# A change to a kernel

A Trainium2 kernel in raw Bass. Each change is traced through the code before it is run; then its result is given, and at the end why.

## The inputs

From the reference program:

~~~python
kernel_name = 'mk_seq_preln_d2_jaxref_r8_7814f9'
~~~

The reference program's inputs, by name, type and shape:

~~~text
L0_attn_x: float32 [8, 512, 128]
L0_attn_w: float32 [384, 128]
L0_attn_w_out: float32 [128, 128]
L0_ffn_router_w: float32 [8, 128]
L0_ffn_w1: float32 [8, 128, 512]
L0_ffn_b1: float32 [8, 512]
L0_ffn_w2: float32 [8, 512, 128]
L0_ffn_b2: float32 [8, 128]
L1_attn_w_attn: float32 [128, 144]
L1_attn_w_proj: float32 [128, 128]
L1_ffn_w_freq_real: float32 [128, 128]
L1_ffn_w_freq_imag: float32 [128, 128]
L1_ffn_bias: float32 [128]
~~~

## The kernel

This version passes the check below. Parts that the changes do not touch are left out, as marked.

~~~python
from collections import namedtuple
from contextlib import ExitStack
import concourse.bass as bass
from concourse import mybir
F32 = mybir.dt.float32
BF16 = mybir.dt.bfloat16
U32 = mybir.dt.uint32
I32 = mybir.dt.int32
ALU = mybir.AluOpType
ACT = mybir.ActivationFunctionType
AX = mybir.AxisListType
P = 128
HEADS = 16
# ... lines 14 to 16 left out
PARTS = 3
class Signal:
    START = 1
    def __init__(self, sem, per, step=1):
        self.sem, self.per, self.step = sem, per, step
    def at(self, turn, nth):
        return turn * (self.per * self.step) + (nth * self.step + self.START)
    def total(self, raised):
        return raised + self.START
def build(nc, x_in, w_qkv, w_out, router_w, w1, b1, w2, b2, w_attn, w_proj, wf_re, wf_im, f_bias,
          consts, out, layout):
    B, T, D = x_in.shape
    E, _, H = w1.shape
    NT = T // P
    L = D // HEADS
    CAP = max(1, int(T * 2.0 / E) + 1)
    HC = H // P
    SCALE = float(L) ** -0.5
# ... lines 35 to 41 stand in the diff
        def sb(name, shape, dt=F32):
            return ctx.enter_context(nc.sbuf_tensor(name, shape, dt))
        made = []
# ... lines 45 to 47 left out
        def psum(name, banks):
            return ctx.enter_context(nc.psum_tensor(name, [P, 512 * banks], F32))
        bank = {i: psum(f"bank{i}", 1) for i in (0, 1, 2, 7)}
        wide, wide2 = psum("wide", 2), psum("wide2", 2)
        bank[5], bank[6] = wide2[:, 0:512], wide2[:, 512:1024]
        x_sb = sb("x_sb", [P, B, NT, D])
        cst = sb("cst", [P, layout["width"]])
        def const(name):
            a, n = layout[name]
            return cst[:, a:a + n]
# ... lines 58 to 66 left out
        b2_raw = sb("b2_raw", [E, D])
        b2T = sb("b2T", [P, E])
        lg = sb("lg", [P, B, NT, E])
        preset = sb("preset", [P, 16])
        wo_sb = sb("wo_sb", [P, D])
        r_raw = sb("r_raw", [E, D])
        w1_sb = sb("w1_sb", [P, E, H])
        w2_sb = sb("w2_sb", [P, E, HC, D])
        b1_raw = sb("b1_raw", [E * HC, P])
        b1T = sb("b1T", [P, E * HC])
        b2rep = sb("b2rep", [P, E, D])
        wa_sb = sb("wa_sb", [P, D + 2 * L])
        wp_sb = sb("wp_sb", [P, D])
        wf_sb = sb("wf_sb", [P, 2, D])
        fb_sb = sb("fb_sb", [P, D])
        a12 = sb("a12", [P, 2, D])
# ... lines 83 to 89 stand in the diff
        sd = sb("sd", [P, B, NT])
        rstd = sb("rstd", [P, B, NT])
        shift1 = sb("shift1", [P, B, NT])
        xln = sb("xln", [P, NT, D])
        xT = sb("xT", [P, T])
# ... lines 95 to 101 left out
        def scratch(name, shape, dt=F32):
            return stage[0].enter_context(nc.sbuf_tensor(name, shape, dt))
# ... lines 104 to 106 left out
        s_c = signal("consts_loaded", 1, 16)
# ... lines 108 to 112 left out
        s_zero = signal("unused_rows_zeroed")
# ... lines 114 to 123 left out
        def x_loads(sp, i):
            for b in range(i * B // 2, (i + 1) * B // 2):
                sp.dma_start(x_sb[:, b], x_in[b].rearrange("(k p) d -> p k d", p=P)).then_inc(s_x[i].sem, 16)
        def prep_sync(sp):
            x_loads(sp, 0)
            sp.dma_start(cst[:, :], consts).then_inc(s_c.sem, 16)
# ... lines 130 to 134 left out
            ):
                sp.dma_start(dst, src).then_inc(s_we.sem, 16)
            sp.dma_start(b2rep[:, :, :], b2.rearrange("(a e) d -> a e d", a=1).broadcast_to([P, E, D])).then_inc(s_we.sem, 16)
# ... lines 138 to 151 left out
        def prep_pe(pe):
            pe.wait_ge(s_started, LIN)
            pe.wait_ge(s_c.sem, s_c.total(16))
# ... lines 155 to 165 left out
            nc.tensor.matmul(bank[2][:, D:2 * D], re, dft_ns, start=False, stop=True).then_inc(s_prep_t.sem, 1)
            pe.wait_ge(s_prep_v.sem, s_prep_v.total(4))
            nc.tensor.matmul(bank[5][:, 0:D], a12[:, 0, :], dft_c, start=True, stop=False)
            nc.tensor.matmul(bank[5][:, 0:D], a12[:, 1, :], dft_ns, start=False, stop=True).then_inc(s_prep_t.sem, 1)
            pe.wait_ge(s_prep_v.sem, s_prep_v.total(6))
            nc.tensor.matmul(bank[7][:, 0:E], center, rT, start=True, stop=True).then_inc(s_prep_t.sem, 1)
        def prep_pe_logits(pe):
            pe.wait_ge(s_prep_v.sem, s_prep_v.total(8))
            nc.tensor.matmul(bank[7][:, E:2 * E], woT[:, :], rTc[:, :], start=True, stop=True).then_inc(s_prep_t.sem, 1)
        def prep_dve(dve):
            dve.wait_ge(s_c.sem, s_c.total(16))
            nc.vector.tensor_copy(ident_bf[:, :], ident).then_inc(s_idb.sem, 1)
            dve.wait_ge(s_prep_t.sem, s_prep_t.total(1))
            nc.vector.tensor_copy(wqT[:, 0:3 * D], bank[0][:, 0:3 * D]).then_inc(s_prep_v.sem, 1)
            nc.vector.tensor_copy(rT, bank[1][:, 0:E]).then_inc(s_prep_v.sem, 1)
            nc.vector.tensor_copy(b1T[:, :], bank[1][:, 64:64 + E * HC]).then_inc(s_prep_v.sem, 1)
            nc.vector.tensor_copy(a12[:, :, :].rearrange("p a d -> p (a d)"),
                                  bank[2][:, 0:2 * D]).then_inc(s_prep_v.sem, 1)
            nc.vector.tensor_copy(woT[:, :], bank[2][:, 2 * D:3 * D]).then_inc(s_prep_v.sem, 1)
            nc.vector.tensor_copy(b2T[:, :], bank[1][:, E:2 * E]).then_inc(s_prep_v.sem, 1)
            dve.wait_ge(s_prep_t.sem, s_prep_t.total(2))
            nc.vector.tensor_scalar(m_sb[:, :], bank[5][:, 0:D], 1.0 / D, None, ALU.mult).then_inc(s_prep_v.sem, 1)
            dve.wait_ge(s_prep_t.sem, s_prep_t.total(3))
            nc.vector.tensor_copy(rTc[:, :], bank[7][:, 0:E]).then_inc(s_prep_v.sem, 1)
        def prep_dve_logits(dve):
            dve.wait_ge(s_prep_t.sem, s_prep_t.total(4))
            nc.vector.tensor_copy(wor[:, :], bank[7][:, E:2 * E]).then_inc(s_prep_v.sem, 1)
# ... lines 193 to 264 left out
        def dve_lin_qmax(dve, b, par):
            dve.wait_ge(a_qv.sem, a_qv.at(b, NT))
            dve.wait_ge(a_qc.sem, a_qc.at(b, 0))
            nc.vector.tensor_reduce(qmax[:, :].rearrange("p (k h) -> p k h", h=HEADS), queries(par), AX.X, ALU.max).then_inc(a_qmax.sem, 1)
# ... lines 269 to 281 left out
        def dve_lin_prod(dve, b, k):
# ... lines 283 to 285 left out
            nc.vector.tensor_tensor(
                prod[:, k % 2, :].rearrange("p (h m l) -> p h m l", l=L, m=L),
                wide[:, :].rearrange("p (h m l) -> p h m l", l=L, m=L),
                qs[:, k, :].rearrange("p (h l) -> p h l", l=L).unsqueeze(2).broadcast_to([P, HEADS, L, L]), ALU.mult).then_inc(a_prod.sem, 1)
        def dve_lin_reduce(dve, b, k):
# ... lines 291 to 293 left out
            nc.vector.tensor_reduce(
                y_in[:, k, :], prod[:, k % 2, :].rearrange("p (hm l) -> p hm l", l=L), AX.X, ALU.add).then_inc(a_red.sem, 1)
        def dve_lin_state(dve, b):
            dve.wait_ge(a_stp.sem, a_stp.at(b, 1))
            dve.wait_ge(a_yTp.sem, a_yTp.at(b, 0))
            nc.vector.tensor_tensor(state[:, :, :], psS[:, 0:(NT - 1) * D].rearrange("p (k d) -> p k d", d=D),
                                    blockdiag.unsqueeze(1).broadcast_to([P, NT - 1, D]), ALU.mult).then_inc(a_st.sem, 1)
# ... lines 301 to 311 left out
        def dve_lin_turn(dve, b, par, tail=True, front=True):
# ... lines 313 to 352 left out
        def act_lin_xT(act, b):
            act.wait_ge(a_xTp.sem, a_xTp.at(b, 1))
            act.wait_ge(a_qkv.sem, a_qkv.at(b, 0))
            nc.scalar.activation(xT[:, :], psT[:, :], ACT.Copy).then_inc(a_xT.sem, 1)
        def act_lin_kx_qv(act, b, par, k, first=False):
# ... lines 358 to 365 left out
            nc.scalar.activation(qv[:, par, k, :], psq[:, D:3 * D + E], ACT.Copy).then_inc(a_qv.sem, 1)
# ... lines 367 to 370 left out
        def act_lin_qsT(act, b):
            act.wait_ge(a_qsTp.sem, a_qsTp.at(b, 1))
            act.wait_ge(a_yTp.sem, a_yTp.at(b, 0))
            nc.scalar.activation(tT[:, 0:(NT - 1) * P], psT[:, 0:(NT - 1) * P], ACT.Copy).then_inc(a_qsT.sem, 1)
        def act_lin_yT(act, b):
            act.wait_ge(a_yTp.sem, a_yTp.at(b, 1))
            act.wait_ge(a_lgp.sem, a_lgp.at(b, 0))
            nc.scalar.activation(yT[:, :], psY[:, :], ACT.Copy).then_inc(a_yT.sem, 1)
        def act_lin_turn(act, b, par, tail=True, front=True, ahead=True):
# ... lines 380 to 410 left out
        def pool_lin_shift(pool, b, par):
# ... lines 412 to 414 left out
            nc.gpsimd.tensor_tensor(q_sh[:, :, :].rearrange("p k (h l) -> p k h l", l=L), queries(par),
                                    qmax[:, :].rearrange("p (k h) -> p k h", h=HEADS).unsqueeze(3)
                                    .broadcast_to([P, NT, HEADS, L]), ALU.subtract).then_inc(a_qc.sem, 1)
        def pool_lin_logits(pool, b, par):
            pool.wait_ge(a_qv.sem, a_qv.at(b, NT))
            waits_end(pool)
            nc.gpsimd.tensor_tensor(lg[:, b], qv[:, par, :, 2 * D:2 * D + E],
                                    sd[:, b, :].unsqueeze(2).broadcast_to([P, NT, E]), ALU.mult).then_inc(a_lr.sem, 1)
# ... lines 423 to 427 left out
        def pool_lin_outer(pool, b, par, k, first=False):
# ... lines 429 to 440 left out
        def pool_lin_turn(pool, b, par, front=True):
# ... lines 442 to 477 left out
        def pe_lin_key_sums(pe, b, par, first=False):
# ... lines 479 to 534 left out
        def pe_lin_turn(pe, b, par, tail=True, front=True):
# ... lines 536 to 607 left out
        def route_dve(dve):
            nc.vector.scalar_tensor_tensor(out=shift1[:, :, :], in0=mv[:, :, :, 0], scalar=-1.0, in1=rstd[:, :, :],
                                           op0=ALU.mult, op1=ALU.mult).then_inc(s_shift.sem, 1)
            rows = lg[:, :, :, :].rearrange("p b k e -> p (b k) e")
# ... lines 612 to 616 left out
            nc.vector.tensor_reduce(rmax[:, :], rows, AX.X, ALU.max).then_inc(r_soft.sem, 1)
            dve.wait_ge(r_soft.sem, r_soft.total(MAX))
            nc.vector.tensor_tensor(rows, rows, spread(rmax[:, :]), ALU.subtract).then_inc(r_soft.sem, 1)
            dve.wait_ge(r_exp.sem, r_exp.total(1))
            nc.vector.tensor_reduce(rmax[:, :], rows, AX.X, ALU.add).then_inc(r_soft.sem, 1)
# ... lines 622 to 624 left out
            for j in range(NT // 2):
                nc.vector.tensor_tensor(sc[:, j].rearrange("p a b e -> p b a e"), lg[:, :, j::NT // 2, :],
                                        rmax[:, :].rearrange("p (b k) -> p b k", k=NT)[:, :, j::NT // 2].unsqueeze(3)
                                        .broadcast_to([P, B, 2, E]), ALU.mult).then_inc(r_soft.sem, 1)
# ... lines 629 to 685 left out
        def route_pool(pool):
            pool.wait_ge(a_x.sem, a_x.total(B))
            nc.gpsimd.iota(tokens[:, :], [[1, T]], base=0, channel_multiplier=0).then_inc(r_tok.sem, 1)
# ... lines 689 to 716 left out
        def route_sync(sp):
            for b in range(B):
                sp.wait_ge(r_xln.sem, r_xln.total((b + 1) * NT))
                sp.dma_start(of_sequence(xln_dram, b), rx[:, b]).then_inc(r_xd, 16)
        G = B // 2
        BY_PE = (5, 6, 7)
# ... lines 723 to 744 left out
        place = scratch("place", [P, len(BY_PE), T])
# ... lines 746 to 762 left out
        def moe_sync(sp):
            for b in BY_DMA:
                sp.wait_ge(a_x.sem, a_x.total(B))
                sp.dma_start(of_sequence(x_dram, b), x_sb[:, b]).then_inc(m_xw, 16)
            for b in BY_DMA:
                sp.wait_ge(m_sc[b], 16 * E)
                sp.dma_start(x_sb[:, b], of_sequence(x_dram, b)).then_inc(m_back[b], 16)
# ... lines 770 to 806 left out
        def dve_moe_gated(dve, e, half):
# ... lines 808 to 818 left out
            nc.vector.tensor_tensor(yg[:, e % 2, seqs, :], psYe[half][:, :].rearrange("p (b d) -> p b d", d=D),
                                    b2rep[:, e, :].unsqueeze(1).broadcast_to([P, G, D]), ALU.add).then_inc(m_yb, 1)
            dve.wait_ge(m_yb, 2 * e + half + 1)
            nc.vector.tensor_tensor(yg[:, e % 2, seqs, :], yg[:, e % 2, seqs, :],
                                    gate[:, seqs, e].unsqueeze(2).broadcast_to([P, G, D]), ALU.mult).then_inc(m_y, 1)
# ... lines 824 to 835 left out
        def dve_moe_last(dve, stage_no):
# ... lines 837 to 840 left out
            elif stage_no == LAST_HIDDEN:
                nc.vector.tensor_tensor(
                    hl_in[:, :, :, :].rearrange("p e c b -> p (e c) b"),
                    side[:, 0:E * HC * B].rearrange("p (n b) -> p n b", b=B),
                    b1T[:, :].unsqueeze(2).broadcast_to([P, E * HC, B]), ALU.add).then_inc(m_taken, 1)
            elif stage_no == LAST_OUTPUT:
                nc.vector.tensor_tensor(ylT[:, :, :].rearrange("p b e -> p e b"),
                                        side[:, 0:BE].rearrange("p (e b) -> p e b", b=B),
                                        b2T[:, :].unsqueeze(2).broadcast_to([P, E, B]), ALU.add).then_inc(m_taken, 1)
# ... lines 850 to 858 left out
        def dve_moe_stats(dve, n):
            if SEQ[n] in BY_PE:
                dve.wait_ge(m_taken, fill_no["scatter", E - 1, SEQ[n]])
            else:
                dve.wait_ge(m_done, BY_DMA.index(SEQ[n]) + 1)
# ... lines 864 to 919 left out
        def pe_moe_scatter(pe, e, b):
            pe.wait_ge(m_y, 2 * e + b // G + 1)
            pe.wait_ge(m_pl, len(BY_PE) * e + BY_PE.index(b) + 1)
# ... lines 923 to 993 left out
                pe_moe_scatter(pe, E - 1, b)
        Q = lambda name, per=1, step=1: signal("mqa_" + name, per, step)
# ... lines 996 to 1012 stand in the diff
        q_mTp, q_mT, q_mrow = Q("max_T_psum"), Q("max_T"), Q("shift_rows", 1, 16)
        NX = NQ * NT * 2
        slots_of = [[(h, 1) for h in range(4)] if step % NT < 2 else [(0, 2), (2, 2)] for step in range(NQ * NT)]
        first_slot = [sum(map(len, slots_of[:step])) for step in range(NQ * NT + 1)]
        NS = first_slot[-1]
        assert NS % 3 == 0
        q_sp, q_p, q_pc = Q("scores_psum", NS), Q("exp", NS), Q("exp_causal", NX)
        q_av, q_o = Q("values_summed", NQ * NT), Q("o", NQ)
        q_oTp, q_rd, q_y = Q("o_back_psum", NT), Q("sum_inverse", NT), Q("y", NT)
        q_yTp, q_yT, q_prp, q_x = Q("yT_psum"), Q("yT"), Q("projected_psum"), Q("x_updated")
        new_stage()
        wq2 = scratch("wq2", [P, D])
        kv2 = scratch("kv2", [P, NT, 2 * L])
        kp = scratch("kp", [P, PARTS, NT, L], BF16)
        k_rest = scratch("k_rest", [P, NT, L])
# ... lines 1028 to 1035 stand in the diff
        pexp = scratch("pexp", [P, 4, 2, T])
        oT = scratch("oT", [P, 2, NQ, T])
        rd = scratch("rd", [P, 2, HEADS])
        y2 = scratch("y2", [P, NT, D])
        y2T = scratch("y2T", [P, T])
        mask_qk = scratch("mask_qk", [P, T])
# ... lines 1042 to 1048 stand in the diff
        STEPS = NQ * NT
# ... lines 1050 to 1056 stand in the diff
        LAST_TAIL = Tail({(0, "C"): 0, (1, "B"): 1, (2, "A"): 2, (2, "D"): 3}, {(0, "D"): 0, (1, "C"): 1, (2, "B"): 2, (3, "A"): 3},
# ... lines 1058 to 1065 stand in the diff
            spots = "CD" if s == SHIFT_STEP else "BDAC"
            usable = (2, 6)
            if RESIDUAL_STEP < s < STEPS - 1:
                usable += (1,)
# ... lines 1070 to 1076 stand in the diff
                    unit_bank.append(i)
                    unit_before.append(last_in.get(i, -1))
                    last_in[i] = u
                at_unit += n
        assert at_unit == NM and AHEAD == max_in[0, "A"].start
        LAST_IN_BANK = last_in
        LAST_AHEAD = max(u for u in range(AHEAD) if unit_bank[u] == 1)
        FIRST_LATE = max_in[KT_STEP + 1, "A"].start
        AFTER_TAIL = max_in[RESIDUAL_STEP + 1, "A"].start
        LAST_BEFORE_XT = max(u for u in range(FIRST_LATE) if unit_bank[u] == 0)
        IN_LAST_TURN = B - 1
        SQRT_STEP = LAST_TAIL.stats[0]
        FILTER_AT = {s: j for j, s in enumerate((8, 9, 10, 12, 13, 14, 15))}
        assert len(FILTER_AT) == IN_LAST_TURN
        psFT, psFY = bank[0], (bank[2], bank[6])
        def dve_var_eps(dve, norm, lo, hi):
            dve.wait_ge(norm.mv.sem, norm.mv.total(hi))
            if norm is ln4:
                dve.wait_ge(q_xln.sem, q_xln.at(B, 0))
            nc.vector.tensor_scalar(sd[:, lo:hi, :], mv[:, lo:hi, :, 1], EPS, None, ALU.add).then_inc(ln_ve.sem, 1)
        def dve_inverse(dve, lo, hi, nth):
            dve.wait_ge(ln_sd.sem, ln_sd.total(nth))
            nc.vector.reciprocal(rstd[:, lo:hi, :], sd[:, lo:hi, :]).then_inc(ln_rstd.sem, 1)
            dve.wait_ge(ln_rstd.sem, ln_rstd.total(nth))
        def act_std(act, lo, hi, nth, preset=True):
# ... lines 1102 to 1104 left out
            nc.scalar.activation(sd[:, lo:hi, :], sd[:, lo:hi, :], ACT.Sqrt).then_inc(ln_sd.sem, 1)
# ... lines 1106 to 1119 left out
        def act_filter_xT(act, j):
# ... lines 1121 to 1123 left out
            nc.scalar.activation(fxT[:, j % 2, :], psFT[:, :], ACT.Copy).then_inc(f_xT.sem, 1)
# ... lines 1125 to 1131 left out
        def pe_filter_product(pe, j):
# ... lines 1133 to 1135 left out
            else:
                pe.wait_ge(q_mx.sem, q_mx.at(B, 0))
            for k in range(NT):
                ins = nc.tensor.matmul(psFY[j % 2][:, k * D:(k + 1) * D], fxT[:, j % 2, k * P:(k + 1) * P], m_sb[:, :],
# ... lines 1140 to 1146 stand in the diff
                if n:
                    engine.wait_ge(sig.sem, sig.at(b, n))
                if n % 2 == 0:
                    on.tensor_copy(part, whole if n == 0 else rest).then_inc(sig.sem, 1)
                else:
                    on.tensor_tensor(rest, whole if n == 1 else rest, part, ALU.subtract).then_inc(sig.sem, 1)
        def dve_q_parts(dve, b, ops):
            split(dve, nc.vector, q_qpart, b, psA[:, :], q_rest[:, :], [qp[:, n] for n in range(PARTS)], ops)
        def pool_q_parts(pool, b, ops):
            split(pool, nc.gpsimd, q_qpart, b, psA[:, :], q_rest[:, :], [qp[:, n] for n in range(PARTS)], ops)
        def pool_k_parts(pool, b):
            pool.wait_ge(q_kv.sem, q_kv.at(b, 1))
            pool.wait_ge(q_kx.sem, q_kx.at(b, 0))
            split(pool, nc.gpsimd, q_kpart, b, kv2[:, :, 0:L], k_rest[:, :, :], [kp[:, n] for n in range(PARTS)])
# ... lines 1161 to 1178 stand in the diff
                w = P * (k + 1)
                if n == 0:
                    dve.wait_ge(q_mpart.sem, q_mpart.at(b, 0))
                dve.wait_ge(q_smp.sem, q_smp.at(b, n + 1))
                if n >= 4:
                    dve.wait_ge(q_mx.sem, q_mx.at(b, n - 3))
                elif b:
                    dve.wait_ge(q_mx.sem, q_mx.at(b - 1, NM - 3 + n))
                for hh in range(nh):
                    at = slice(hh * w, hh * w + w)
                    ins = nc.vector.tensor_tensor_reduce(
                        out=masked[:, n % 4, at], in0=bank_of(n)[:, at], in1=mask_qk[:, T - w:T], scale=1.0, scalar=LEAST,
                        op0=ALU.add, op1=ALU.max, accum_out=mx[:, k, h + hh:h + hh + 1])
                ins.then_inc(q_mx.sem, 1)
        bank_in_turn = lambda n: bank[unit_bank[n]]
        bank_at_start = lambda n: psM4[n % len(psM4)]
        def dve_shift(dve, b):
            dve.wait_ge(q_mx.sem, q_mx.at(b, NM))
            dve.wait_ge(q_mTp.sem, q_mTp.at(b, 0))
            split(dve, nc.vector, q_mpart, b, mx[:, :, :], mx[:, :, :], [mp[:, :, n, :] for n in range(PARTS)])
        def dve_shift_T(dve, b):
            dve.wait_ge(q_mTp.sem, q_mTp.at(b, 1))
            dve.wait_ge(q_mrow.sem, q_mrow.at(b, 0))
            nc.vector.tensor_copy(mT[:, :], psA[:, :].bitcast(BF16)[0:PARTS * HEADS, 0:T]).then_inc(q_mT.sem, 1)
        def dve_divide(dve, b, k):
            dve.wait_ge(q_oTp.sem, q_oTp.at(b, k + 1))
            ps = psT[:, :].rearrange("p (h c) -> p h c", c=32)
            nc.vector.reciprocal(rd[:, k % 2, :], ps[:, :, L]).then_inc(q_rd.sem, 1)
# ... lines 1207 to 1240 left out
        def mqa_dve(dve):
# ... lines 1242 to 1249 left out
            nc.vector.tensor_copy(wq2[:, :].rearrange("p (a l h) -> p a l h", a=2, l=L),
                                  wa_sb[:, 0:D].rearrange("p (a h l) -> p a l h", a=2, l=L)).then_inc(q_init.sem, 1)
            dve_moe_add(dve, last_scatter(SEQ[2]), SEQ[2])
            dve_moe_stats(dve, 2)
            dve_moe_stats(dve, 3)
            dve_moe_add_rest(dve, SEQ[4])
            dve_moe_stats(dve, 4)
# ... lines 1257 to 1264 stand in the diff
            for n in range(5, B):
                dve_moe_add_rest(dve, SEQ[n])
                dve_moe_stats(dve, n)
            dve_var_eps(dve, ln3, 2, B)
            dve_max(dve, 0, range(PER_QUAD), bank_at_start)
            dve_inverse(dve, 2, B, 4)
            dve_ln3_shift(dve, 2, B)
            dve_max(dve, 0, range(PER_QUAD, 2 * PER_QUAD), bank_at_start)
            dve_q_parts(dve, 1, range(1, 5))
            dve_max(dve, 0, range(2 * PER_QUAD, NM), bank_at_start)
            dve_shift(dve, 0)
            dve_shift_T(dve, 0)
            dve_max(dve, 1, range(AHEAD), bank_in_turn)
            for b in range(B):
                dve_turn(dve, b, tail=b > 0, middle=b + 1 < B, front=b + 2 < B)
# ... lines 1280 to 1297 left out
        def pool_causal(pool, b, n):
            pool.wait_ge(q_p.sem, q_p.at(b, first_slot[n // 2] + (1 + n % 2) * len(slots_of[n // 2]) // 2))
            waits_end(pool)
            nc.gpsimd.affine_select(out=pexp[:, n % 4, :, 0:P], in_=pexp[:, n % 4, :, 0:P],
                                    pattern=[[0, 2], [1, P]], compare_op=ALU.is_ge, fill=0.0, base=0,
# ... lines 1303 to 1310 stand in the diff
                if front and s == SLOT_STEP:
                    pool_k_slots(pool, b + 2)
                pool_causal(pool, b, 2 * s)
                pool_causal(pool, b, 2 * s + 1)
        def mqa_pool(pool):
            pool_k_parts(pool, 0)
# ... lines 1317 to 1323 stand in the diff
                pool_turn(pool, b, middle=b + 1 < B, front=b + 2 < B)
        def act_xln(act, b, tiles=range(NT)):
            act.wait_ge(q_xTp.sem, q_xTp.at(b, 0))
# ... lines 1327 to 1329 left out
        def act_xT(act, b):
            act.wait_ge(q_xTp.sem, q_xTp.at(b, 1))
            act.wait_ge(q_kvp.sem, q_kvp.at(b, 0))
            nc.scalar.activation(xT[:, :], psA[:, :], ACT.Copy).then_inc(q_xT.sem, 1)
        def act_q_first_part(act, b):
            act.wait_ge(q_qp.sem, q_qp.at(b, 1))
            act.wait_ge(q_qpart.sem, q_qpart.at(b, 0))
            for half in range(2):
                act.wait_ge(q_row[half].sem, q_row[half].at(b, 0))
            nc.scalar.activation(qp[:, 0, :], psA[:, :], ACT.Copy).then_inc(q_qpart.sem, 1)
        def act_kv(act, b):
            act.wait_ge(q_kvp.sem, q_kvp.at(b, 1))
            act.wait_ge(q_kpart.sem, q_kpart.at(b, 0))
# ... lines 1343 to 1353 stand in the diff
                if parts is not None and i not in parts:
                    continue
                m = first_slot[step] + i
                act.wait_ge(q_sp.sem, q_sp.at(b, m + 1))
                act.wait_ge(q_av.sem, q_av.at(b, step - 1 if b or step else 0))
                nc.scalar.activation(pexp[:, (2 * step + h // 2) % 4, h % 2:h % 2 + nh, 0:w],
                                     psE[m % 3][:, 0:nh * w].rearrange("p (h t) -> p h t", h=nh),
                                     ACT.Exp, scale=SCALE).then_inc(q_p.sem, 1)
        def act_quad(act, b, qd):
            act.wait_ge(q_av.sem, q_av.at(b, (qd + 1) * NT))
            act.wait_ge(q_oTp.sem, q_oTp.at(b - 1 if b else 0, 0))
            nc.scalar.activation(oT[:, b % 2, qd, :], psO[:, :], ACT.Copy).then_inc(q_o.sem, 1)
        def act_yT(act, b):
            act.wait_ge(q_yTp.sem, q_yTp.at(b, 1))
            act.wait_ge(q_prp.sem, q_prp.at(b, 0))
            nc.scalar.activation(y2T[:, :], psT[:, :], ACT.Copy).then_inc(q_yT.sem, 1)
        def act_turn(act, b, tail=True, front=True):
            for s in range(STEPS):
# ... lines 1372 to 1384 left out
                if front and s in XLN_STEPS:
                    i = XLN_STEPS.index(s)
# ... lines 1387 to 1389 left out
                if front and s == Q_STEP:
                    act_q_first_part(act, b + 2)
# ... lines 1392 to 1398 stand in the diff
            act_xln(act, 0)
            act_xT(act, 0)
            for b in BY_DMA:
                act.wait_ge(m_back[b], 16)
# ... lines 1403 to 1409 stand in the diff
                act.wait_ge(q_kTp.sem, q_kTp.at(b, 1))
                nc.scalar.activation(kTm[0:QR, b, :], psA[:, :].bitcast(BF16)[0:QR, 0:T], ACT.Copy).then_inc(q_kTm.sem, 1)
# ... lines 1412 to 1425 left out
        def q_rows(queue, b, half):
            if b >= QB:
# ... lines 1428 to 1442 stand in the diff
            sp_shift_rows(sp, 0)
            for b in range(B - 1):
                if b + 2 < B:
                    q_rows(sp, b + 2, 0)
                    q_rows(sp, b + 2, 1)
                sp_shift_rows(sp, b + 1)
        def pe_xT(pe, b, first=False):
            pe.wait_ge(q_xln.sem, q_xln.at(b, NT))
            if not first:
                pe.wait_ge(q_mx.sem, q_mx.at(b - 1, LAST_BEFORE_XT + 1))
            elif b:
                pe.wait_ge(q_kTm.sem, q_kTm.at(b, 0))
            for k in range(NT):
                ins = nc.tensor.transpose(psA[:, k * P:(k + 1) * P], xln[:, k, :], ident)
            ins.then_inc(q_xTp.sem, 1)
        def pe_q(pe, b):
            pe.wait_ge(q_xT.sem, q_xT.at(b, 1))
            pe.wait_ge(q_init.sem, q_init.total(1))
            nc.tensor.matmul(psA[:, :], wq2[:, :], xT[:, :], start=True, stop=True).then_inc(q_qp.sem, 1)
        def pe_kv(pe, b):
            pe.wait_ge(q_qpart.sem, q_qpart.at(b, 2))
            n = 2 * L
            for k in range(NT):
                ins = nc.tensor.matmul(psA[:, k * n:(k + 1) * n], xT[:, k * P:(k + 1) * P], wa_sb[:, D:D + n],
# ... lines 1467 to 1487 stand in the diff
                if before >= 0:
                    pe.wait_ge(q_mx.sem, q_mx.at(b, before + 1))
                elif i == 0:
                    pe.wait_ge(q_mT.sem, q_mT.at(b - 1, 1))
                else:
                    pe.wait_ge(q_mx.sem, q_mx.at(b - 1, NM if b == 1 else LAST_IN_BANK[i] + 1))
                if n >= AFTER_TAIL and i == 1:
# ... lines 1495 to 1506 stand in the diff
                pe.wait_ge(q_kTm.sem, q_kTm.at(b + 1, 1))
            for k in range(NT):
                ins = nc.tensor.transpose(psA[:, :].bitcast(BF16)[0:PARTS * HEADS, k * P:(k + 1) * P],
                                          mp[:, k].rearrange("p n h -> p (n h)"), ident_bf[:, :])
            ins.then_inc(q_mTp.sem, 1)
# ... lines 1512 to 1529 stand in the diff
            w = T - P * j
            pe.wait_ge(q_pc.sem, q_pc.at(b, 2 * step + 2))
            if j == 0:
                pe.wait_ge(q_v.sem, q_v.at(b, 1))
                pe.wait_ge(q_o.sem, q_o.at(b, qd))
            for g in range(4):
                ins = nc.tensor.matmul(psO[32 * g:32 * g + 32, j * P:T], vx[:, b % 2, j, :],
                                       pexp[:, (2 * step + g // 2) % 4, g % 2, 0:w], start=j == 0, stop=j == NT - 1)
            ins.then_inc(q_av.sem, 1)
        def pe_back(pe, b, k):
# ... lines 1540 to 1542 left out
            else:
                pe.wait_ge(q_mx.sem, q_mx.at(B, 0) if b + 2 >= B else q_mx.at(b + 2, LAST_AHEAD + 1))
# ... lines 1545 to 1559 left out
        def pe_turn(pe, b, tail=True, middle=True, front=True):
            for s in range(STEPS):
                for place in PLACES:
# ... lines 1563 to 1588 left out
                    if front and (s, place) == (Q_STEP, "B"):
                        pe_q(pe, b + 2)
                    if front and (s, place) == (KV_STEP, "B"):
                        pe_kv(pe, b + 2)
                    if front and (s, place) == (KT_STEP, "B"):
                        pe_kT(pe, b + 2)
        def mqa_pe(pe):
# ... lines 1596 to 1600 left out
            pe.wait_ge(q_init.sem, q_init.total(4))
            pe_xT(pe, 1, first=True)
            pe_q(pe, 1)
# ... lines 1604 to 1612 stand in the diff
            for b in range(B):
                pe_turn(pe, b, tail=b > 0, middle=b + 1 < B, front=b + 2 < B)
            pe_filter_product(pe, IN_LAST_TURN - 1)
# ... lines 1616 to 1621 left out
        def filter_sync(sp):
            for j in range(B):
                sp.wait_ge(f_x.sem, f_x.at(j, 1))
                sp.dma_start(out[SEQ[j]].rearrange("(k p) d -> p k d", p=P), x_sb[:, SEQ[j]]).then_inc(f_out.sem, 16)
            sp.wait_ge(f_out.sem, f_out.total(16 * B))
        block = ctx.enter_context(nc.Block())
        @block.sync
        def _(sp):
            prep_sync(sp)
            sp.wait_ge(s_started, ALL)
# ... lines 1632 to 1636 left out
        def _(act):
            prep_act(act)
            act.wait_ge(s_started, LIN)
            act.wait_ge(s_c.sem, s_c.total(16))
# ... lines 1641 to 1648 left out
        @block.tensor
        def _(pe):
            prep_pe(pe)
            lin_pe(pe)
            pe.wait_ge(s_started, ALL)
            route_pe(pe)
            moe_pe(pe)
# ... lines 1656 to 1663 stand in the diff
                    dve.wait_ge(s_x[i // 2].sem, s_x[i // 2].total(16 * B // 2))
                ln1.dve_sequences(dve, i, 2)
            ln1.dve_var_eps(dve, B // 2)
# ... lines 1667 to 1673 left out
            route_dve(dve)
            moe_dve(dve)
            mqa_dve(dve)
# ... lines 1677 to 1682 stand in the diff
            mqa_pool(pool)
def constants():
    import numpy as np
    n = np.arange(P)
    angle = 2.0 * np.pi * ((n[:, None] * n[None, :]) % P) / P
    head = n // 8
    parts = {
        "ident": np.eye(P),
        "tri": n[:, None] <= n[None, :],
        "ones": np.ones((P, P)),
        "dft_c": np.cos(angle),
        "dft_s": np.sin(angle),
        "dft_ns": -np.sin(angle),
        "blockdiag": head[:, None] == head[None, :],
        "causal_qk": np.where(n[:, None] < n[None, :], NEG, 0.0),
        "half_base": 512.0 * ((n[:, None] % 64) // 8) + 256.0 * (n[:, None] // 64),
# ... lines 1699 to 1705 stand in the diff
        layout[name] = (at, a.shape[1])
        at += a.shape[1]
    layout["width"] = at
    return layout, np.concatenate([np.asarray(a, np.float32) for a in parts.values()], axis=1)
# ... lines 1710 to 1712 left out
def kernel(**inputs):
    import numpy as np
# ... lines 1715 to 1728 left out
~~~

## The check

Each version is built for the chip and then run in the instruction-level simulator with its race detector on. The run must end, and the outputs must be finite and agree with the reference within bounds. A version can fail by a data race, a semaphore race, a deadlock, NaN or inf, wrong values, a read of memory that it has not written, or a refusal by the build. The simulator fills memory that was never written with NaN and refuses most reads of bytes that still belong to an earlier tile.

## Change 1, to the kernel above

~~~diff
--- before.py
+++ after.py
@@ -35,7 +35,11 @@
     BE = B * E
     GC = 344
     assert CAP == P + 1 and D == P and E * CAP == 3 * GC and BE == 64
-    QR = PARTS * PARTS * L
+    BLOCKS = 2 * P // 16 - 1
+    QR = BLOCKS * L
+    LARGE = 6 * L
+    ROWS_OF_HALF = (((0, 3, 5), (1, 4, 6), (2, 7, 14)), ((8, 11, 13), (9, 12, 6), (10, 7, 14)))
+    KEYS_IN_BLOCKS = ((0, 0, 2, 0, 3), (1, 0, 2, 3, 5), (1, 0, 1, 7, 8), (2, 0, 2, 5, 7))
     NQ = HEADS // 4
     QB = 3
     with ExitStack() as ctx:
@@ -83,7 +87,7 @@
         m_sb = sb("m_sb", [P, D])
         ident_bf = sb("ident_bf", [P, P], BF16)
         rest_l = sb("rest_l", [BE, T])
-        kTm = sb("kTm", [P, 2, T], BF16)
+        kTm = sb("kTm", [P, QB, T], BF16)
         qT = sb("qT", [P, QB, HEADS, T], BF16)
         st6 = sb("st6", [P, 2, NT, 6])
         mv = sb("mv", [P, B, NT, 2])
@@ -996,17 +1000,18 @@
         q_init = Q("buffers_set")
         q_xln, q_xTp, q_xT, q_qp = Q("xln", NT), Q("xT_psum"), Q("xT"), Q("q_psum")
         q_kvp, q_kv, q_kpart, q_qpart = Q("kv_psum"), Q("kv"), Q("k_parts", 5), Q("q_parts", 5)
-        q_v, q_kx = Q("v"), Q("k_slots", PARTS)
-        q_kTp, q_kTm, q_kTe = Q("kT_psum"), Q("kT_for_max"), Q("kT_for_exp")
+        q_v, q_kx = Q("v"), Q("k_slots", len(KEYS_IN_BLOCKS))
+        q_kTp, q_kTm = Q("kT_psum"), Q("kT")
         q_row = [Q(f"q_rows_of_half_{half}", PARTS * PARTS, 16) for half in range(2)]
         F = lambda name, per=1, step=1: signal("filter_" + name, per, step)
         f_c, f_xln, f_xTp, f_xT, f_yp, f_b, f_x, f_out = (
             F("centered"), F("xln"), F("xT_psum"), F("xT"), F("y_psum"), F("biased"), F("x_updated"), F("stored", 1, 16))
         max_units = []
-        for h0 in range(0, HEADS, 4):
+        for h0 in range(0, HEADS // 2, 4):
             for k in range(NT):
                 nh = max(1, 4 // (k + 1) if k != 2 else 1)
-                max_units += [(k, h, nh) for h in range(h0, h0 + 4, nh)]
+                for h in range(h0, h0 + 4, nh):
+                    max_units += [(k, h, nh), (k, h + HEADS // 2, nh)]
         NM = len(max_units)
         PER_QUAD = NM // NQ
         q_smp, q_mx, q_mpart = Q("max_scores_psum", NM), Q("max", NM), Q("max_parts", 5)
@@ -1028,8 +1033,7 @@
         qp = scratch("qp", [P, PARTS, T], BF16)
         q_rest = scratch("q_rest", [P, T])
         vx = scratch("vx", [P, 2, NT, 32])
-        kx3 = scratch("kx3", [P, NT, PARTS, PARTS, L], BF16)
-        kTe = scratch("kTe", [P, 2, T], BF16)
+        kx3 = scratch("kx3", [P, NT, 2, 8, L], BF16)
         mx = scratch("mx", [P, NT, HEADS])
         mp = scratch("mp", [P, NT, PARTS, HEADS], BF16)
         mT = scratch("mT", [PARTS * HEADS, T], BF16)
@@ -1042,7 +1046,7 @@
         fx = scratch("fx", [P, 2, NT, D])
         fxT = scratch("fxT", [P, 2, T])
         masked = scratch("masked", [P, 4, T])
-        causal_qk, shift_rows = const("causal_qk"), const("shift_rows")
+        causal_qk = const("causal_qk")
         psM4 = (bank[1], bank[2], bank[6], bank[7])
         psA, psT, psO = bank[0], bank[1], bank[7]
         psE = (wide[:, 0:512], wide[:, 512:1024], wide2[:, 0:512])
@@ -1050,7 +1054,7 @@
         XLN_STEPS, XT_STEP, Q_STEP, KV_STEP, K_SPLIT_STEP, SLOT_STEP, KT_STEP = (0, 1), 2, 3, 5, 6, 7, 8
         Q_SPLIT_STEPS = (4, 5)
         RESIDUAL_STEP = 6
-        KTE_STEP, SHIFT_STEP = 2, 12
+        V_STEP, SHIFT_STEP = 2, 12
         Tail = namedtuple("Tail", "back divide yT yT_copy project residual stats")
         TAIL = Tail({(0, "D"): 0, (1, "D"): 1, (2, "D"): 2, (3, "D"): 3}, {(1, "B"): 0, (2, "B"): 1, (3, "B"): 2, (4, "B"): 3},
                     (4, "D"), 5, (6, "B"), (RESIDUAL_STEP, "D"), (7, "B"))
@@ -1058,8 +1062,8 @@
                          (3, "B"), 3, (4, "D"), (5, "B"), (6, "B"))
         tail_of = lambda b: LAST_TAIL if b == B - 1 else TAIL
         PLACES = "ABCD"
-        IN_STEP = (4, 3, 2, 2, 1, 2, 2, 2, 5, 4, 3, 3, 2, 4, 2, 3)
-        AHEAD = sum(IN_STEP[SHIFT_STEP:])
+        PAIRS_IN_STEP = (2, 2, 1, 1, 1, 1, 1, 0, 2, 2, 2, 1, 1, 1, 2, 2)
+        AHEAD = 2 * sum(PAIRS_IN_STEP[SHIFT_STEP:])
         max_in, unit_bank, unit_before, last_in = {}, [], [], {}
         at_unit = 0
         for s in (*range(SHIFT_STEP, STEPS), *range(SHIFT_STEP)):
@@ -1070,7 +1074,7 @@
             if s < XT_STEP or s > KT_STEP and s != SHIFT_STEP:
                 usable += (0,)
             for spot in PLACES:
-                n = 0 if spot not in spots else IN_STEP[s] // len(spots) + (spots.index(spot) < IN_STEP[s] % len(spots))
+                n = 2 * (spot in spots[:PAIRS_IN_STEP[s]])
                 max_in[s, spot] = range(at_unit, at_unit + n)
                 for u in max_in[s, spot]:
                     i = min(usable, key=lambda i: (last_in.get(i, -1), i == 0))
@@ -1140,7 +1144,9 @@
                                        start=True, stop=True)
             ins.then_inc(f_yp.sem, 1)
         def fill_k_slots(ops, n):
-            return ops(kx3[:, :, :, n, :], kp[:, n].unsqueeze(2).broadcast_to([P, NT, PARTS, L]))
+            part, g0, ng, lo, hi = KEYS_IN_BLOCKS[n]
+            return ops(kx3[:, :, g0:g0 + ng, lo % 8:lo % 8 + hi - lo, :],
+                       kp[:, part].unsqueeze(2).unsqueeze(2).broadcast_to([P, NT, ng, hi - lo, L]))
         def split(engine, on, sig, b, whole, rest, parts, ops=range(2 * PARTS - 1)):
             for n in ops:
                 part = parts[n // 2]
@@ -1161,18 +1167,13 @@
         def pool_k_slots(pool, b):
             pool.wait_ge(q_kpart.sem, q_kpart.at(b, 5))
             pool.wait_ge(q_kTp.sem, q_kTp.at(b, 0))
-            for n in range(PARTS):
+            for n in range(len(KEYS_IN_BLOCKS)):
                 fill_k_slots(nc.gpsimd.tensor_copy, n).then_inc(q_kx.sem, 1)
         def pool_v(pool, b, par):
             pool.wait_ge(q_kv.sem, q_kv.at(b, 1))
             if b:
                 pool.wait_ge(q_av.sem, q_av.at(b - 1, 0))
             nc.gpsimd.tensor_copy(vx[:, par, :, 0:L], kv2[:, :, L:2 * L]).then_inc(q_v.sem, 1)
-        def pool_kTe(pool, b, par):
-            pool.wait_ge(q_kTm.sem, q_kTm.at(b, 1))
-            if b:
-                pool.wait_ge(q_sp.sem, q_sp.at(b - 1, 0))
-            nc.gpsimd.tensor_copy(kTe[0:QR, par, :], kTm[0:QR, par, :]).then_inc(q_kTe.sem, 1)
         def dve_max(dve, b, units, bank_of):
             for n in units:
                 k, h, nh = max_units[n]
@@ -1257,8 +1258,7 @@
             dve_q_parts(dve, 0, range(1, 5))
             nc.vector.memset(mask_qk[:, 0:T - P], 0.0)
             nc.vector.tensor_copy(mask_qk[:, T - P:T], causal_qk).then_inc(q_init.sem, 1)
-            nc.vector.memset(vx[:, :, :, :], 0.0)
-            nc.vector.tensor_copy(kTe[64:P, :, :], shift_rows[64:P, :].unsqueeze(2).broadcast_to([64, 2, T])).then_inc(q_init.sem, 1)
+            nc.vector.memset(vx[:, :, :, :], 0.0).then_inc(q_init.sem, 1)
             dve.wait_ge(q_init.sem, q_init.total(3))
             nc.vector.memset(vx[:, :, :, L:L + 1], 1.0).then_inc(q_init.sem, 1)
             dve.wait_ge(q_init.sem, q_init.total(4))
@@ -1303,8 +1303,7 @@
                                     channel_multiplier=-1).then_inc(q_pc.sem, 1)
         def pool_turn(pool, b, middle=True, front=True):
             for s in range(STEPS):
-                if middle and s == KTE_STEP:
-                    pool_kTe(pool, b + 1, 1 - b % 2)
+                if middle and s == V_STEP:
                     pool_v(pool, b + 1, 1 - b % 2)
                 if front and s == K_SPLIT_STEP:
                     pool_k_parts(pool, b + 2)
@@ -1317,7 +1316,6 @@
             pool_k_slots(pool, 0)
             pool.wait_ge(q_init.sem, q_init.total(4))
             pool_v(pool, 0, 0)
-            pool_kTe(pool, 0, 0)
             pool_k_parts(pool, 1)
             pool_k_slots(pool, 1)
             for b in range(B):
@@ -1343,11 +1341,11 @@
             act.wait_ge(q_v.sem, q_v.at(b, 0))
             nc.scalar.activation(kv2[:, :, :], psA[:, 0:NT * 2 * L].rearrange("p (k n) -> p k n", k=NT),
                                  ACT.Copy).then_inc(q_kv.sem, 1)
-        def act_kT(act, b, par):
+        def act_kT(act, b):
             act.wait_ge(q_kTp.sem, q_kTp.at(b, 1))
-            act.wait_ge(q_smp.sem, q_smp.at(b - 1, 0))
-            act.wait_ge(q_kTe.sem, q_kTe.at(b - 1, 0))
-            nc.scalar.activation(kTm[0:QR, par, :], psA[:, :].bitcast(BF16)[0:QR, 0:T], ACT.Copy).then_inc(q_kTm.sem, 1)
+            if b >= QB:
+                act.wait_ge(q_sp.sem, q_sp.at(b - QB, NS))
+            nc.scalar.activation(kTm[0:QR, b % QB, :], psA[:, :].bitcast(BF16)[0:QR, 0:T], ACT.Copy).then_inc(q_kTm.sem, 1)
         def act_exp(act, b, step, parts=None):
             w = T - P * (step % NT)
             for i, (h, nh) in enumerate(slots_of[step]):
@@ -1392,7 +1390,7 @@
                 if front and s == KV_STEP:
                     act_kv(act, b + 2)
                 if front and s == KT_STEP:
-                    act_kT(act, b + 2, b % 2)
+                    act_kT(act, b + 2)
         def mqa_act(act):
             act_std(act, 0, 2, 3)
             act.wait_ge(s_shift.sem, s_shift.total(3))
@@ -1403,7 +1401,7 @@
             act_q_first_part(act, 0)
             act_xln(act, 1)
             act_kv(act, 0)
-            act.wait_ge(s_zero.sem, s_zero.total(2))
+            act.wait_ge(s_zero.sem, s_zero.total(3))
             for b in range(2):
                 if b:
                     act_kv(act, 1)
@@ -1428,15 +1426,15 @@
                 queue.wait_ge(q_sp.sem, q_sp.at(b - QB, NS))
             for n in range(PARTS):
                 queue.wait_ge(q_qpart.sem, q_qpart.at(b, 2 * n + 1))
-                for j in range(PARTS):
-                    row = (n * PARTS + j) * L
+                for block in ROWS_OF_HALF[half][n]:
+                    row = block * L
                     queue.dma_start(qT[row:row + L, b % QB, 8 * half:8 * half + 8, :],
                                     qp[64 * half:64 * half + 64, n, :]).then_inc(q_row[half].sem, 16)
         def sp_shift_rows(sp, b):
             sp.wait_ge(q_mT.sem, q_mT.at(b, 1))
             sp.dma_start(qT[QR:QR + PARTS, b % QB, :, :], mT[:, :]).then_inc(q_mrow.sem, 16)
         def mqa_sync(sp):
-            sp.wait_ge(s_zero.sem, s_zero.total(2))
+            sp.wait_ge(s_zero.sem, s_zero.total(3))
             q_rows(sp, 0, 0)
             q_rows(sp, 1, 0)
             q_rows(sp, 1, 1)
@@ -1467,21 +1465,26 @@
                                        start=True, stop=True)
             ins.then_inc(q_kvp.sem, 1)
         def pe_kT(pe, b):
-            pe.wait_ge(q_kx.sem, q_kx.at(b, PARTS))
+            pe.wait_ge(q_kx.sem, q_kx.at(b, len(KEYS_IN_BLOCKS)))
             pe.wait_ge(q_kv.sem, q_kv.at(b, 1))
             for k in range(NT):
                 ins = nc.tensor.transpose(psA[:, :].bitcast(BF16)[0:QR, k * P:(k + 1) * P],
-                                          kx3[:, k].rearrange("p n j l -> p (n j l)"), ident_bf[:, :])
+                                          kx3[:, k].rearrange("p g n l -> p (g n l)")[:, 0:QR], ident_bf[:, :])
             ins.then_inc(q_kTp.sem, 1)
-        def pe_max_unit(pe, b, n, place):
+        def pe_max_pair(pe, b, n, places):
             k, h, nh = max_units[n]
-            pe.wait_ge(q_row[h // 8].sem, q_row[h // 8].at(b, PARTS * PARTS))
+            for half in range(2):
+                pe.wait_ge(q_row[half].sem, q_row[half].at(b, PARTS * PARTS))
             pe.wait_ge(q_kTm.sem, q_kTm.at(b, 1))
             w = P * (k + 1)
             for hh in range(nh):
-                ins = nc.tensor.matmul(place[:, hh * w:(hh + 1) * w], qT[:, b % QB, h + hh, k * P:(k + 1) * P],
-                                       kTm[:, b % 2, 0:w], start=True, stop=True)
-            ins.then_inc(q_smp.sem, 1)
+                for half, place in enumerate(places):
+                    rows = slice(64 * half, 64 * half + LARGE)
+                    ins = nc.tensor.matmul(place[:, hh * w:(hh + 1) * w],
+                                           qT[rows, b % QB, 8 * half + h + hh, k * P:(k + 1) * P],
+                                           kTm[rows, b % QB, 0:w], start=True, stop=True)
+                    if hh == nh - 1:
+                        ins.then_inc(q_smp.sem, 1)
         def pe_max(pe, b, units, front):
             for n in units:
                 i, before = unit_bank[n], unit_before[n]
@@ -1495,12 +1498,13 @@
                     pe.wait_ge(q_x.sem, q_x.at(b - 1, 0))
                 if n >= FIRST_LATE and i == 0 and front:
                     pe.wait_ge(q_kTm.sem, q_kTm.at(b + 1, 1))
-                pe_max_unit(pe, b, n, bank[i])
+                if n % 2:
+                    pe_max_pair(pe, b, n - 1, (bank[unit_bank[n - 1]], bank[i]))
         def pe_max_at_start(pe, units):
-            for n in units:
+            for n in units[::2]:
                 if n >= len(psM4):
-                    pe.wait_ge(q_mx.sem, q_mx.at(0, n - len(psM4) + 1))
-                pe_max_unit(pe, 0, n, psM4[n % len(psM4)])
+                    pe.wait_ge(q_mx.sem, q_mx.at(0, n - len(psM4) + 2))
+                pe_max_pair(pe, 0, n, (psM4[n % len(psM4)], psM4[n % len(psM4) + 1]))
         def pe_shift(pe, b, front):
             pe.wait_ge(q_mpart.sem, q_mpart.at(b, 5))
             if front:
@@ -1512,18 +1516,16 @@
         def pe_scores(pe, b, step, parts=None):
             qd, j = divmod(step, NT)
             w = T - P * j
-            par = b % 2
             if step == 0:
                 pe.wait_ge(q_mrow.sem, q_mrow.at(b, 1))
-                pe.wait_ge(q_kTe.sem, q_kTe.at(b, 1))
             for i, (h, nh) in enumerate(slots_of[step]):
                 if parts is not None and i not in parts:
                     continue
                 m = first_slot[step] + i
                 pe.wait_ge(q_p.sem, q_p.at(b, m - 2 if b or m >= 2 else 0))
                 for hh in range(nh):
-                    ins = nc.tensor.matmul(psE[m % 3][:, hh * w:(hh + 1) * w], kTe[:, par, j * P:(j + 1) * P],
-                                           qT[:, b % QB, 4 * qd + h + hh, j * P:T], start=True, stop=True)
+                    ins = nc.tensor.matmul(psE[m % 3][:, hh * w:(hh + 1) * w], kTm[0:QR + PARTS, b % QB, j * P:(j + 1) * P],
+                                           qT[0:QR + PARTS, b % QB, 4 * qd + h + hh, j * P:T], start=True, stop=True)
                 ins.then_inc(q_sp.sem, 1)
         def pe_values(pe, b, step):
             qd, j = divmod(step, NT)
@@ -1604,9 +1606,9 @@
             pe.wait_ge(m_done, len(BY_DMA))
             pe_max_at_start(pe, range(2 * PER_QUAD))
             pe_kv(pe, 1)
-            pe_max_at_start(pe, range(2 * PER_QUAD, 3 * PER_QUAD))
+            pe_max_at_start(pe, range(2 * PER_QUAD, 3 * PER_QUAD + 1))
             pe_kT(pe, 1)
-            pe_max_at_start(pe, range(3 * PER_QUAD, NM))
+            pe_max_at_start(pe, range(3 * PER_QUAD + 1, NM))
             pe_shift(pe, 0, True)
             pe_max(pe, 1, range(AHEAD), True)
             pe_scores(pe, 0, 0)
@@ -1656,8 +1658,8 @@
             mqa_pe(pe)
         @block.vector
         def _(dve):
-            nc.vector.memset(kTm[64:P, :, :], 0.0).then_inc(s_zero.sem, 1)
-            nc.vector.memset(qT[64:P, :, :, :], 0.0).then_inc(s_zero.sem, 1)
+            nc.vector.memset(qT[64:P, :, 0:HEADS // 2, :], 0.0).then_inc(s_zero.sem, 1)
+            nc.vector.memset(qT[0:64, :, HEADS // 2:HEADS, :], 0.0).then_inc(s_zero.sem, 1)
             dve.wait_ge(s_started, LIN)
             for i in range(B // 2):
                 if i % 2 == 0:
@@ -1677,6 +1679,9 @@
         @block.gpsimd
         def _(pool):
             start_signals(pool)
+            pool.wait_ge(s_c.sem, s_c.total(16))
+            nc.gpsimd.tensor_copy(kTm[96:P, :, :], const("shift_rows")[96:P, :].unsqueeze(2).broadcast_to([P - 96, QB, T])).then_inc(s_zero.sem, 1)
+            pool.wait_ge(s_zero.sem, s_zero.total(3))
             lin_pool(pool)
             route_pool(pool)
             moe_pool(pool)
@@ -1699,7 +1704,7 @@
         "row_base": np.broadcast_to(512.0 * (np.arange(64) // 8)[None, :], (P, 64)),
         "center": np.eye(P) - 1.0 / P,
         "seqmask": ((n[:, None] % 64) // 8) == np.arange(8)[None, :],
-        "shift_rows": np.where((n >= 72) & (n < 75), -1.0, 0.0)[:, None],
+        "shift_rows": np.where((n >= 120) & (n < 123), -1.0, 0.0)[:, None],
     }
     layout, at = {}, 0
     for name, a in parts.items():
~~~

### Trace

1. The hunks, in order.
- Constants: BLOCKS = 15, so QR goes 72 → 120; LARGE = 48; ROWS_OF_HALF and KEYS_IN_BLOCKS are new.
- kTm goes from 2 slots to QB = 3.
- Signals: q_kx per turn 3 → 4; q_kTe is gone; max_units interleaves head h with h + 8.
- kx3 becomes [P, 4, 2, 8, 8]; kTe is removed, and with it the shift_rows name.
- PAIRS_IN_STEP replaces IN_STEP; fill_k_slots, pool_k_slots and act_kT change; pool_kTe is removed.
- One q_init increment moves to the vx memset.
- s_zero waits go to total(3).
- q_rows, pe_kT, pe_max_pair, pe_max, pe_max_at_start, pe_scores and the starting ranges change.
- DVE zeroes two parts of qT; Pool fills kTm[96:P]; the shift_rows constant moves to rows 120..122.

2. Sizes. D = 128, L = 8, E = 8, B = 8, T = 512, NT = 4. Per partition kTm grows 1 KiB for the whole kernel, kTe gives back 2 KiB in its stage, and kx3 goes from 576 to 1024 bytes. The growth is small and the full total cannot be formed.

3. Do the 15 blocks give all nine products once per head half? The key fill gives blocks 0-2 and 8-10 part 0; 3, 4, 11, 12 part 1; 7 part 1; 5, 6, 13, 14 part 2. Half 0: q0 in 0, 3, 5 meets k0, k1, k2; q1 in 1, 4, 6 meets k0, k1, k2; q2 in 2, 7, 14 meets k0, k1, k2. Half 1: q0 in 8, 11, 13; q1 in 9, 12, 6; q2 in 10, 7, 14: again k0, k1, k2 each. The max uses rows 0..47 or 64..111, six products per half (q0k0, q1k0, q2k0, q0k1, q1k1, q0k2). What it omits is tiny, and the max only shifts a softmax whose sum takes the same shift. Values hold.

4. Are the unused rows zero? Heads 0..7 use blocks 0..7 and 14; rows 64..111 come from `memset(qT[64:P, :, 0:HEADS // 2, :], 0.0)`. Heads 8..15 use 6..14; rows 0..47 come from the other memset. Rows 120..122 are written by sp_shift_rows. pe_scores reads 0:123, all covered, and no later DMA touches the zero rows of any slot.

5. Is kTm complete? ACT writes 0:120 of slot b%3; Pool writes 96:128 of all three slots first, with -1 in rows 120..122, after `pool.wait_ge(s_c.sem, s_c.total(16))`. ACT's first write follows `s_zero.total(3)` = 4, met only by the start, two DVE memsets and the Pool copy together. PE sees Pool's rows through q_kTm. SP waits on the same total before its row DMAs. Nothing before the consts DMA on SP waits for Pool, so Pool's new wait ends.

6. Could act_kT overwrite keys in use? In turn t, step 8, it writes slot (t+2)%3 = (t-1)%3. It waits `q_sp.at(b - QB, NS)`, all scores of t-1, and that sequence's max matmuls came earlier on PE. The Trainium skill (TensorE) states that matmuls start and complete in program order. That covers the removed q_smp and q_kTe waits.

7. kx3: unwritten columns? Columns 120..127 (block 15) are never filled, and pe_kT slices `[:, 0:QR]`. The four copies raise q_kx by 4, matching `at(b, 4)`. The copy's pattern has four free dims (4, ng, cnt, 8) with a repeated source. The Trainium skill describes an engine operand as a start address with pairs in a 4-D layout and a separate channel count, so four free dims fit; the three-dim limit it names is for a tensor_tensor form.

8. Units. Each h0 gives 2+4+8+8 = 22, so NM = 44 and PER_QUAD = 11. PAIRS_IN_STEP sums to 22 pairs; steps 12..15 hold 6, AHEAD = 12, and max_in[0,"A"] starts at 12. Both asserts hold.

9. Do the two matmuls of a pair ever share a bank? They come from row tiles 0 and 64, and the Trainium skill (PSUM) says different row tiles must not write one bank together. By hand: u0→2, u1→6, u2→1, u3→0, u4→2, u5→6, u6→1, u7→0, u8→2, u9→6, u10→0, u11→2; middle u20→2, u21→6, u30→1, u31→2, u32→6, u33→1; last u42→0, u43→2. The least recently used bank is taken from at least two, so neighbours always differ. At the start the indices are (0,1) or (2,3) of psM4.

10. Reuse waits. pe_max runs the waits for both n-1 and n before issuing; unit_before is never the pair's other member (u33 waits for u30). At the start, n = 4 waits count 2, units 0 and 1 read; n = 42 waits 40, so units 38 and 39 are free. q_smp rises for half 0, then half 1, the order dve_max reads.

11. Do the start ranges split a pair? 0..21, 22..33, 34..43: all even starts. pe_kv(1) needs DVE's q parts, issued after unit 21, and PE has issued 0..21 by then.

12. Both q_row halves are now needed at unit 0 rather than half 1 at unit 22. Can this lock? mqa_sync issues (0,0), (1,0), (1,1); the issue of (0,1) stands in left-out lines. act_q_first_part(1) waits for `q_row[half].at(1, 0)`, and pe_kv(1) waits on that part, so the rows of (0,1) must be issued before it. The inputs are q parts of sequence 0, the first copied by ACT in act_q_first_part, the others split by DVE before its first dve_max. No printed line makes them depend on a max unit. Later turns issue both halves back to back on SP before sp_shift_rows.

13. Other bank users. LAST_BEFORE_XT = 19, LAST_AHEAD = 6, FIRST_LATE = 34, AFTER_TAIL = 30 are recomputed from the same table. u3 in bank 0 waits q_mT; u34 waits q_kTm; pe_back waits count 7.

14. q_init: wq2 1, mask 2, vx memset 3, then the ones after total(3) make 4. pool_v follows total(4).

15. Operands: K = 48 at partitions 0 and 64 for both operands is an allowed start; Pool's copy starts at 96 with 32 partitions, SBUF to SBUF; transposes give 120 PSUM partitions.

16. No fault was found. The riskiest new access is the pair of row-tiled matmuls, closed by `min(usable, key=...)`, which never repeats a bank within a pair. What remains is left-out code: the queue for q_rows(0,1), and the DVE turn order. The forecast is a pass.

Verdict before the run: it passes the check (chance of passing: 82 in 100).

### Result

The version passed the check. It also gave the right result on a Trainium2 chip.

## Why change 1 passed

A near version failed with a data race:

~~~text
RaceCondition: Serialization hazard (Pool instruction with Q7 core 0 reading SBUF partitions 96-111 then Pool instruction with Q7 core 6 reading SBUF partitions 96-111): the earlier instruction is Pool instruction #5 and engine Pool is only synchronized with Pool instructions through #4 when the current instruction issues; two Q7 cores both reading, or both writing, the same 16 SBUF partitions at the same time can corrupt data and hang the Pool engine (seen on trn2 hardware). Make the Pool engine wait for the earlier instruction's completion before it issues the current one.
Earlier instruction:
[cut]
~~~

From that version to this one:

~~~diff
--- before.py
+++ after.py
@@ -1682,4 +1682,5 @@
             pool.wait_ge(s_c.sem, s_c.total(16))
             nc.gpsimd.tensor_copy(kTm[96:P, :, :], const("shift_rows")[96:P, :].unsqueeze(2).broadcast_to([P - 96, QB, T])).then_inc(s_zero.sem, 1)
+            pool.wait_ge(s_zero.sem, s_zero.total(3))
             lin_pool(pool)
             route_pool(pool)
~~~

The easiest place to break was on Pool. `nc.gpsimd.tensor_copy(kTm[96:P, :, :], const("shift_rows")[96:P, :]...)` starts at partition 96. Its Q7 cores are counted from there, so core 0 handles 96-111 and core 1 handles 112-127. A following Pool instruction that starts at partition 0 gives 96-111 to core 6.

The deciding rule comes from the message: two cores both reading, or both writing, the same 16 partitions at once can corrupt data and hang Pool. The Trainium skill (GPSIMD) adds that consecutive Pool instructions are no barrier between cores.

`pool.wait_ge(s_zero.sem, s_zero.total(3))`, between the copy and `lin_pool(pool)`, closes it. With START = 1 it waits for 4: the start, two DVE memsets and the Pool copy. All are needed, so the copy has completed.

The near version lacks exactly this line, and its message names core 0, then core 6, reading 96-111, with Pool synchronized only through #4 while #5 is the earlier instruction. The text of both instructions is cut. Core 0 on 96-111 means an operand that starts at 96, as this copy's does, and the added line makes Pool wait for this copy, so #5 is the copy; the later one is likely an early one of `lin_pool`.

The trace in hindsight. The forecast was right, but the trace never met the risk that the near version shows. Step 5 counted total(3) = 4 correctly and used it for ACT and SP. Step 15 passed the copy as "starts at 96 with 32 partitions" without asking which cores serve it, and no step named Pool's own wait as ordering the copy before `lin_pool`. Step 16 put the main risk on the row-tiled pair; its bank table in step 9 recounts correctly.

No step states a falsehood. Step 12 rested on left-out lines for the issue of `q_rows` (0,1); the pass settles in the simulator that this does not lock, and that the left-out turn order fits.

To carry over. When a change adds a Pool instruction whose operands start at a partition other than 0, map its Q7 cores from that start, and look for a wait on its completion before the next Pool instruction that touches the same partitions from another start.
